# A change to a kernel

A Trainium2 kernel in raw Bass. Each change is traced through the code before it is run; then its result is given, and at the end why.

## The inputs

From the reference program:

~~~python
kernel_name = 'mk_metaformer_d4_conv_nhwc256_r4_f9f41d'
~~~

The reference program's inputs, by name, type and shape:

~~~text
x: float32 [2, 16, 16, 64]
L0_conv_in_proj_w: float32 [64, 256]
L0_conv_conv_w: float32 [128, 128, 3, 3]
L0_conv_conv_b: float32 [128]
L0_conv_xproj_w: float32 [192, 128]
L0_conv_dt_w: float32 [4, 128, 16]
L0_conv_dt_b: float32 [4, 128]
L0_conv_A_logs: float32 [4, 128, 16]
L0_conv_Ds: float32 [4, 128]
L0_conv_out_proj_w: float32 [128, 64]
L0_ffn_Wr: float32 [64, 8]
L0_ffn_br: float32 [8]
L0_ffn_ln_g: float32 [8, 64]
L0_ffn_ln_b: float32 [8, 64]
L0_ffn_W1: float32 [8, 64, 256]
L0_ffn_b1: float32 [8, 256]
L0_ffn_W2: float32 [8, 256, 64]
L0_ffn_b2: float32 [8, 64]
L1_conv_qkv_w: float32 [192, 64]
L1_conv_qkv_b: float32 [192]
L1_conv_proj_w: float32 [64, 64]
L1_conv_proj_b: float32 [64]
L1_conv_rpb: float32 [8, 13, 13]
L1_ffn_Wg: float32 [64, 8]
L1_ffn_bg: float32 [8]
L1_ffn_W1: float32 [8, 64, 256]
L1_ffn_b1: float32 [8, 256]
L1_ffn_W2: float32 [8, 256, 64]
L1_ffn_b2: float32 [8, 64]
L2_conv_W1: float32 [64, 16]
L2_conv_b1: float32 [16]
L2_conv_W2: float32 [16, 36]
L2_conv_b2: float32 [36]
L2_ffn_gate_w: float32 [64, 8]
L2_ffn_gate_b: float32 [8]
L2_ffn_w1: float32 [8, 64, 256]
L2_ffn_b1: float32 [8, 256]
L2_ffn_w2: float32 [8, 256, 64]
L2_ffn_b2: float32 [8, 64]
L3_conv_W: float32 [64, 64]
L3_ffn_gate_w: float32 [64, 16]
L3_ffn_gate_b: float32 [16]
L3_ffn_w1: float32 [16, 64, 128]
L3_ffn_w2: float32 [16, 64, 128]
L3_ffn_w3: float32 [16, 128, 64]
~~~

## The kernel

This version passes the check below. Parts that the changes do not touch are left out, as marked.

~~~python
from contextlib import ExitStack
import concourse.bass as bass
from concourse import mybir
import numpy as np
ALU = mybir.AluOpType
ACT = mybir.ActivationFunctionType
F32 = mybir.dt.float32
BF16 = mybir.dt.bfloat16
X_AXIS = mybir.AxisListType.X
P = 128
BATCH, SIDE, CH = 2, 16, 64
TOKENS = BATCH * SIDE * SIDE
TB = TOKENS // P
HALVES = P // CH
# ... lines 15 to 17 left out
INNER, STATE, RANK, DIRS = 128, 16, 16, 4
# ... lines 19 to 21 left out
SEQ = SIDE * SIDE
PARTS = 3
PAIRS_PER_DIR = GROUPS * PER_GROUP // 2
PAIRS = DIRS * PAIRS_PER_DIR
# ... lines 26 to 29 left out
KEYS = KEY_ROWS * SIDE
KEY_HALF = KEYS // 2
# ... lines 32 to 35 left out
TAP_BLOCKS = [(0, 1), (4, 5), (6, 7), (3, 2), (8,)]
CAPACITY = 80
E_OF = [8, 8, 8, 16]
# ... lines 39 to 45 stand in the diff
LOG_C2, LOG_C1, LOG_C0 = 0.32755528, -1.5263569653, 3.0529197377
def build(nc, d, out):
    ctx = ExitStack()
    with ctx:
        def sb(name, shape, dt=F32):
            return ctx.enter_context(nc.sbuf_tensor(name, shape, dt))
        def sem(name):
            return ctx.enter_context(nc.semaphore(name))
        ps = ctx.enter_context(nc.psum_tensor("ps", [P, 8, BANK], F32))
        def bank(i):
            return ps[:, i, :]
        def decay_banks(i):
            return ps[:, 2 * (i % 2):2 * (i % 2) + 2, :]
        def gate_bank(j):
            return 5 if j == 2 else 1 + 2 * (j % 2)
        def turn_bank(n, image):
            return bank((0, 5 if n % 2 else 1)[image])
# ... lines 63 to 83 left out
        def col(name, i=0):
            o = COLS_AT[name][0] + i
            return cols[:, o:o + 1]
# ... lines 87 to 89 left out
        def row(name):
            o, n = ROWS_AT[name]
            return rows[:, o:o + n]
        x = sb("x", [P, 9, TB, CH])
        xn = sb("xn", [P, TB, HALVES * CH])
        xt = sb("xt", [P, TOKENS])
        stats = sb("stats", [P, TB, 6])
        mv = sb("mv", [P, TB, 2])
# ... lines 98 to 103 stand in the diff
        aneg = sb("aneg", [P, 64])
        w_out = sb("w_out", [P, CH])
        idle = sb("idle", [P, 512], BF16)
# ... lines 107 to 118 left out
        def view(at, n):
            return arena[:, at:at + n]
# ... lines 121 to 129 left out
        w_xdt = view(28544, DIRS * P)[0:RANK].rearrange("p (k c) -> p k c", k=DIRS)
        w_dt = view(29056, DIRS * P)[0:RANK].rearrange("p (k c) -> p k c", k=DIRS)
        w_fdt = view(29568, DIRS * P).rearrange("p (k c) -> p k c", k=DIRS)
        d_mix = view(30080, 2 * P).rearrange("p (k c) -> p k c", k=2)
        alog = view(30592, P)[0:64]
# ... lines 135 to 155 stand in the diff
        sm = view(5120, 16 * KEYS).rearrange("p (r k) -> p r k", r=16)
        pr = view(7936, 16 * KEYS).rearrange("p (r k) -> p r k", r=16)
        pt = view(23688, 4 * 512)[0:KEY_HALF].rearrange("p (r l) -> p r l", r=4)
        vz = view(26248, 2048)[0:KEY_HALF].rearrange("p (u h c) -> p u h c", u=8, h=HEADS)
        at = view(28296, 1024).rearrange("p (a l) -> p a l", a=2)
# ... lines 161 to 163 left out
        lg = sb("lg", [P, 64]); dl = sb("dl", [P, 64]); c1 = sb("c1", [P, 64]); oh1 = sb("oh1", [P, 64])
# ... lines 165 to 174 left out
        load = {n: sem("l_" + n) for n in LOADS}
        dve_step, pool_step = sem("dve_step"), sem("pool_step")
        var_ready, rstd_ready, ln_ready = sem("var_ready"), sem("rstd_ready"), sem("ln_ready")
        xt_padded, w_i2_padded = sem("xt_padded"), sem("w_i2_padded")
        xt_ps, xt_sb, resid = sem("xt_ps"), [sem("xt_sb_act"), sem("xt_sb_dve")], sem("resid")
        zeroed = sem("zeroed")
        zmax_ready, square_ready, log_at_ready = sem("zmax_ready"), sem("square_ready"), sem("log_at_ready")
        half_c1_set = sem("half_c1_set")
        prep_ps, fdt_ps, aexp_ready, aneg_ready = sem("prep_ps"), sem("fdt_ps"), sem("aexp_ready"), sem("aneg_ready")
        fdt_sb, bias_seen, w1_scaled = sem("fdt_sb"), sem("bias_seen"), sem("w1_scaled")
        xi_ps, z_ps, xp_ready, conv_ps, u0_ready = sem("xi_ps"), sem("z_ps"), sem("xp_ready"), sem("conv_ps"), sem("u0_ready")
        zs_ready = sem("zs_ready")
# ... lines 187 to 199 stand in the diff
        gated_ready, proj_ps = sem("gated_ready"), sem("proj_ps")
        logits, gap, gap_act, w_ready, wt_ps, wt_sb = (sem(n) for n in ("logits", "gap", "gap_act", "w_ready", "wt_ps", "wt_sb"))
        hid_ps, hid_ready, y_ready, wb_ps, wb_sb, comb = (sem(n) for n in ("hid_ps", "hid_ready", "y_ready", "wb_ps", "wb_sb", "comb"))
        acc_ready, out_ps, gate_ready = sem("acc_ready"), sem("out_ps"), sem("gate_ready")
        oh_ready, count_ps = sem("oh_ready"), sem("count_ps")
        bias_ready = sem("bias_ready")
        qk_ps, v_ps, q_sb, k_sb, v_sb = (sem(n) for n in ("qk_ps", "v_ps", "q_sb", "k_sb", "v_sb"))
        score, masked, negmax, prob, pt_ps, pt_sb, pv = (sem(n) for n in ("score", "masked", "negmax", "prob", "pt_ps", "pt_sb", "pv"))
        inverse, normed, apr_ps = (sem(n) for n in ("inverse", "normed", "apr_ps"))
        at_sb = [sem("at_sb_dve"), sem("at_sb_act")]
        ih_ps, ih_sb, pad_ready, wq_ps, prod_ready, inv_ps = (sem(n) for n in ("ih_ps", "ih_sb", "pad_ready", "wq_ps", "prod_ready", "inv_ps"))
        stored = sem("stored")
        block = ctx.enter_context(nc.Block())
        def high(v2d):
            return v2d.bitcast(BF16).rearrange("p (l two) -> p l two", two=2)[:, :, 1]
        def tiles(v, n=TB):
            return v.rearrange("p (t e) -> p t e", t=n)
        def spread_last(v, n):
            return v.unsqueeze(2).to_broadcast([v.shape[0], v.shape[1], n])
        def probs_copy(eng, h, g):
# ... lines 220 to 222 left out
            src, dst = bank(5 + g)[0:KEY_HALF], pt[:, 2 * (h % 2) + g]
            if g == 0:
                eng.activation(dst, src, ACT.Copy).then_inc(pt_sb[0], 1)
            else:
                eng.tensor_copy(dst, src).then_inc(pt_sb[1], 1)
        pt_sb = [sem("pt_sb_act"), sem("pt_sb_dve")]
        qz_ready = [sem("qz_ready_dve"), sem("qz_ready_act")]
# ... lines 230 to 233 left out
        def delta_u(eng, k):
# ... lines 235 to 238 left out
            eng.tensor_tensor(dd[:, k, 1], dd[:, k, 0], u[:, k], ALU.mult).then_inc(u_made(k)[0], 1)
        def u_made(k):
            return delta_u_ready[k // 2], k % 2 + 1
        def lost(eng, k):
            eng.wait_ge(z1_ready, k + 1)
            eng.tensor_tensor(z1[k], zmax[:, k], z1[k], ALU.subtract).then_inc(lost_ready, 1)
        def log1p(eng, k):
# ... lines 246 to 248 left out
            eng.tensor_tensor(z1[k], z1[k], dd[:, k, 1], ALU.add).then_inc(log1p_ready[on], 1)
        def part(eng, k, r):
# ... lines 251 to 257 left out
            src = (dd[:, k] if r == 0 else res[:, k % 2, 0]).rearrange("p v l -> p (v l)")
# ... lines 259 to 262 left out
        def _(sp):
            def get(name, dst, src):
                sp.dma_start(dst, src).then_inc(load[name], 16)
# ... lines 266 to 269 left out
            get("alog", alog, d["alog"])
            get("w_xdt", w_xdt, d["w_xdt"])
            get("w_dt", w_dt, d["w_dt"])
            get("w_conv", w_conv, d["w_conv"])
# ... lines 274 to 280 stand in the diff
            get("w2_0", w2[0], d["w2_0"])
            get("rpb", bias[:], d["rpb"])
            get("w_qk", w_qk[:], d["w_qk"])
            get("w_v", w_v[:], d["w_v"])
            get("w_pr", w_pr[:], d["w_pr"])
            get("w_i1", w_i1[:], d["w_i1"])
# ... lines 287 to 300 stand in the diff
        @block.gpsimd
        def _(pool):
            def rsqrt(n):
                w = 2 if n == 1 else 1
                pool.wait_ge(var_ready, n + 1)
                pool.tensor_tensor(rstd[:, 0:w], ve[:, 0:w], mhalf[:, 0:w], ALU.pow).then_inc(rstd_ready, 1)
            pool.memset(mhalf[:], -0.5).then_inc(pool_step, 1)
            pool.memset(idle[:], 0.0).then_inc(pool_step, 1)
            pool.memset(xt[:], 0.0).then_inc(xt_padded, 1)
            pool.memset(xp, 0.0).then_inc(zeroed, 1)
            pool.memset(log_from[:], LOG_FROM).then_inc(zeroed, 1)
            pool.memset(half_c1[:], LOG_C1 / 2).then_inc(half_c1_set, 1)
# ... lines 313 to 319 stand in the diff
                if i == 0:
                    pool.wait_ge(bc_sb, 2)
                elif i % PAIRS_PER_DIR == 0:
                    pool.wait_ge(bc_sb, 2 * k + 2)
                if i >= HC_SLOTS:
                    pool.wait_ge(sum_done, (i - HC_SLOTS) // 2 + 1)
                pool.wait_ge(scan_done, i + 1)
                c_all = bc[:, k, 1].unsqueeze(1).to_broadcast([P, 2, 2 * SEQ])
                pool.tensor_tensor(hc[:, i % HC_SLOTS], states[i % 4], c_all, ALU.mult).then_inc(hc_done, 1)
# ... lines 329 to 333 left out
                    delta_u(pool, {9: 2, 13: 3}[i])
                if i in (4, 10, 18):
# ... lines 336 to 371 stand in the diff
                        w = pr[:, TB * (h % 4):TB * (h % 4) + TB]
                        pool.tensor_tensor(w, w, spread_last(rrec[:, TB * h:TB * h + TB], KEYS), ALU.mult).then_inc(normed, 1)
        @block.scalar
        def _(act):
            act.wait_ge(xt_padded, 1)
            def turned(n):
# ... lines 378 to 387 stand in the diff
            act.activation(zs, bank(2), ACT.Silu).then_inc(zs_ready, 1)
            act.wait_ge(load["cols"], 16)
            act.wait_ge(conv_ps, 1)
            act.activation(u[:, 0], bank(3), ACT.Silu, bias=col("conv_b")).then_inc(u0_ready, 1)
            act.preload_act_table_set("natural_log_exp_and_others")
            act.wait_ge(zeroed, 2)
            act.activation(log_at[:], log_from[:], ACT.Ln, bias=1.0).then_inc(log_at_ready, 1)
            def bc_copy(q):
# ... lines 396 to 398 left out
                act.activation(bc[:, q // 2, q % 2], bank(7), ACT.Copy).then_inc(bc_sb, 1)
            def log_of(k):
                act.wait_ge(zmax_ready, k + 1)
                act.activation(dd[:, k, 1], zmax[:, k], ACT.Ln, bias=1.0).then_inc(log_ready, 1)
            def square(k):
                act.wait_ge(zmin_ready, k + 1)
                act.activation(z_[k], zmin[k], ACT.Square, bias=half_c1[:]).then_inc(square_ready, 1)
            for k in range(DIRS):
                act.wait_ge(dts_ps, k + 1)
                act.activation(dd[:, k, 1], bank(k), ACT.Abs, bias=col("dt_b", k)).then_inc(abs_ready, 1)
                act.wait_ge(abs_ready, k + 1)
                act.activation(z_[k], dd[:, k, 1], ACT.Exp, scale=-1.0).then_inc(z_ready, 1)
                act.activation(dd[:, k, 0], bank(k), ACT.Relu, bias=col("dt_b", k)).then_inc(relu_ready, 1)
                if k == 0:
                    log_of(0)
                if k == 2:
                    act.wait_ge(rev_ps, 1)
                    act.activation(u[:, 1], bank(5), ACT.Copy).then_inc(u_back_ready, 1)
                if k == 1:
# ... lines 418 to 421 left out
                    act.activation(aneg[:], aexp[:], ACT.Copy, scale=-1.0).then_inc(aneg_ready, 1)
            bc_copy(1)
            act.wait_ge(half_c1_set, 1)
            for i in range(PAIRS):
# ... lines 426 to 428 left out
                for s, (g, m) in enumerate(pair_tiles[i]):
# ... lines 430 to 432 left out
                    act.activation(a, a, ACT.Exp, scale=aneg[:, q:q + 1]).then_inc(exp_done, 1)
                if i == 0:
                    act.activation(grid(u[:, 3]), columns_first(u[:, 1]), ACT.Copy).then_inc(u_back_ready, 1)
                if i in (1, 4, 5):
                    log_of({1: 1, 4: 2, 5: 3}[i])
# ... lines 438 to 447 stand in the diff
                    act.wait_ge(hid_ps, base + j + 1)
                    if j >= RING:
                        act.wait_ge(y_ready, base_w + (j - RING) // 4 + 1)
                    p, q = divmod(j, 4)
# ... lines 452 to 477 stand in the diff
            act.wait_ge(b1f_ready, 1)
            experts(0, ACT.Gelu)
# ... lines 480 to 482 left out
            act.activation(qf, bank(1), ACT.Identity, bias=col("q_b")).then_inc(q_sb, 1)
            act.wait_ge(q_sb, 1)
            for h in range(1, HEADS, 2):
                act.activation(qz[:, h], qf, ACT.Copy, scale=head_mask[:, h:h + 1]).then_inc(qz_ready[1], 1)
# ... lines 487 to 497 left out
            act.activation(at[:, 1], bank(7), ACT.Copy).then_inc(at_sb[1], 1)
            act.preload_act_table(ACT.Gelu)
            turned(3)
# ... lines 501 to 507 stand in the diff
                           xt[0:CH].rearrange("p (b h w) -> p b h w", b=2, h=SIDE), ACT.Copy).then_inc(pad_ready, 1)
# ... lines 509 to 519 stand in the diff
            for j in range(16):
                act.wait_ge(hid_ps, 48 + j + 1)
                if j >= 2:
                    act.wait_ge(hid_ready, 48 + j - 1)
                act.activation(gate[:, j % 2], bank(gate_bank(j)), ACT.Silu).then_inc(gate_ready, 1)
                if j == 2:
                    act.wait_ge(gap, 4)
                    act.activation(th[:], m2[:], ACT.Tanh, scale=-0.5).then_inc(gap_act, 1)
# ... lines 528 to 532 left out
        def _(pe):
# ... lines 534 to 546 left out
            def turned(n):
                for side in range(2):
                    pe.wait_ge(xt_sb[side], n + 1)
            def got(*names):
                for n in names:
                    pe.wait_ge(load[n], 16)
# ... lines 553 to 563 left out
            pe.matmul(bank(1), w_in[:, 0:INNER], xt[:], start=True, stop=True).then_inc(xi_ps, 1)
            pe.matmul(bank(2), w_in[:, INNER:], xt[:], start=True, stop=True).then_inc(z_ps, 1)
# ... lines 566 to 588 left out
            dts(3)
            pe.wait_ge(diag_ready, 1)
# ... lines 591 to 604 stand in the diff
                k = i // PAIRS_PER_DIR
                whole = dd[:, k, v] if part == 0 else res[:, k % 2, part - 1, v]
                return high(whole)
            def spread_part(i, v, part):
                done = []
                for s, (g, m) in enumerate(pair_tiles[i]):
                    rows_ = slice(32 * g, 32 * g + 32)
                    src = in_parts(i, v, part)[rows_]
                    if v == 0:
                        src = src.rearrange("p (b l) -> p b l", b=2)[:, :, 1:SEQ]
# ... lines 615 to 624 left out
            def split_known(i, v):
                k, first = divmod(i, PAIRS_PER_DIR)
# ... lines 627 to 645 left out
            def sum_states(q):
                for i in (2 * q, 2 * q + 1):
                    if i < PAIRS - HC_ON_DVE:
                        pe.wait_ge(hc_done, i + 1)
                    else:
                        pe.wait_ge(hc_last, i + 1 - (PAIRS - HC_ON_DVE))
# ... lines 652 to 654 left out
                last.then_inc(sum_done, 1)
# ... lines 656 to 658 left out
            pe.wait_ge(first_cols_zero, 1)
# ... lines 660 to 675 left out
            pe.wait_ge(mul_done, PAIRS)
# ... lines 677 to 682 left out
            last.then_inc(proj_ps, 1)
            def experts(f):
# ... lines 685 to 695 stand in the diff
                    last = pe.matmul(bank(7)[:, t * e_n:(t + 1) * e_n], xt[:, t * P:(t + 1) * P], wr[f][:], start=True, stop=True)
                last.then_inc(logits, 1)
# ... lines 698 to 741 stand in the diff
                        if between and q == per // 2:
                            weights(p)
                        j = per * p + q
                        blk = 4 * p + 2 * (q % 2) + q // 2 if f < 3 else j
                        pe.wait_ge(hid_ready, base + j + 1)
                        o = CH * (q % 2)
                        last = pe.matmul(ps[o:o + CH, 5 + p % 2, :], w2[f][:, blk], hid[:, j % RING],
                                         start=(q < 2), stop=(q >= per - 2), skip_group_check=True)
                    last.then_inc(y_ready, 1)
                def weights_turn():
                    pe.wait_ge(w_ready, f + 1)
                    for t in range(TB):
                        last = pe.transpose(bank(7).bitcast(BF16)[0:PARTS * e_n, t * P:(t + 1) * P],
                                            wp[:, t, 0:PARTS * e_n], ident16)
# ... lines 756 to 761 stand in the diff
                    pe.matmul(bank(7), spread_w[e_n][0:PARTS * e_n, p], wt[0:PARTS * e_n, :], start=True, stop=True).then_inc(wb_ps, 1)
                hidden(0)
                if f == 2:
                    pe.wait_ge(oh_ready, 1)
                    for t in range(TB):
                        for t2 in range(t + 1):
# ... lines 768 to 783 stand in the diff
                              start=(t == 0), stop=False, skip_group_check=True)
                pe.wait_ge(comb, base_w + pairs)
                for t in range(TB):
                    last = pe.matmul(bank(0)[:, t * CH:(t + 1) * CH], tmp[:, (pairs - 1) % 2, t * P:(t + 1) * P], stack_i,
# ... lines 788 to 793 left out
            for a in range(2):
                pe.matmul(bank(1 + a), w_qk[:, a], xt[:], start=True, stop=True).then_inc(qk_ps, 1)
# ... lines 796 to 879 left out
        def _(dve):
# ... lines 881 to 886 left out
            def link(ins):
                mark(ins)
                settle()
            def norm(n):
                src = x[:, n]
# ... lines 892 to 901 left out
                if n == 1:
                    link(dve.tensor_scalar(ve[:, 0], mv[:, :, 1], EPS[n], None, ALU.add))
                    link(dve.reciprocal(sq[:], ve[:, 0]))
                    link(dve.tensor_tensor(sq[:], sq[:], mv[:, :, 1], ALU.mult))
                    dve.tensor_scalar(ve[:, 1], sq[:], EPS[1], None, ALU.add).then_inc(var_ready, 1)
                else:
# ... lines 908 to 923 stand in the diff
            norm(0)
            dve.wait_ge(zeroed, 1)
# ... lines 926 to 941 left out
            def bounded(k):
                dve.wait_ge(z_ready, k + 1)
                dve.tensor_scalar(zmax[:, k], z_[k], LOG_FROM, None, ALU.max).then_inc(zmax_ready, 1)
                dve.tensor_scalar(zmin[k], z_[k], LOG_FROM, None, ALU.min).then_inc(zmin_ready, 1)
                dve.wait_ge(zmax_ready, k + 1)
                dve.tensor_scalar(z1[k], zmax[:, k], 1.0, -1.0, ALU.add, ALU.add).then_inc(z1_ready, 1)
# ... lines 948 to 958 left out
            def delta(k):
# ... lines 960 to 964 left out
                dve.scalar_tensor_tensor(out=dd[:, k, 0], in0=z_[k], scalar=LOG_C2, in1=z1[k],
                                         op0=ALU.mult, op1=ALU.add).then_inc(delta_ready, 1)
# ... lines 967 to 972 left out
            def first_rests(v):
                for r in range(2):
                    if r:
                        dve.wait_ge(rest0_ready[v], 1)
                    src = dd[:, 0, v] if r == 0 else res[:, 0, 0, v]
                    dve.tensor_tensor(res[:, 0, r, v], src, high(src), ALU.subtract).then_inc(rest0_ready[v], 1)
# ... lines 979 to 983 left out
            def times_b(i):
# ... lines 985 to 990 left out
                dve.tensor_tensor(states[i % 4], ps[:, 4:6, :], b_all, ALU.mult).then_inc(mul_done, 1)
            times_b(0)
            for i in range(PAIRS):
# ... lines 994 to 999 left out
                dve.tensor_tensor_scan(h, decay_banks(i).rearrange("p s l -> p (s l)"), h,
                                       0.0, ALU.mult, ALU.add).then_inc(scan_done, 1)
# ... lines 1002 to 1010 left out
            for i in range(PAIRS - HC_ON_DVE, PAIRS):
                dve.wait_ge(scan_done, i + 1)
                dve.wait_ge(sum_done, (i - HC_SLOTS) // 2 + 1)
                dve.tensor_tensor(hc[:, i % HC_SLOTS], states[i % 4], c_all, ALU.mult).then_inc(hc_last, 1)
            dve.wait_ge(bias_seen, 1)
            dve.tensor_tensor(b1f[:], bank(7)[:, 0:16], colv("b1_0"), ALU.add).then_inc(b1f_ready, 1)
            dve.wait_ge(sum_done, PAIRS // 2)
            dve.wait_ge(zs_ready, 1)
            dve.tensor_tensor(gated, bank(6), zs, ALU.mult).then_inc(gated_ready, 1)
            def add(n, src, sem_, count):
                dve.wait_ge(sem_, count)
# ... lines 1022 to 1033 stand in the diff
                        gate_mul(j)
            def router(f):
                e_n = E_OF[f]
# ... lines 1037 to 1043 stand in the diff
                                              op0=ALU.is_ge, op1=ALU.mult))
                link(dve.tensor_reduce(i1[:], tiles(c1[:, 0:n]), X_AXIS, ALU.max))
                gate_muls(f, 0, 1)
# ... lines 1047 to 1059 left out
                else:
                    link(dve.scalar_tensor_tensor(out=d2[:, 0:n], in0=oh1[:, 0:n], scalar=-BIG, in1=dl[:, 0:n],
                                                  op0=ALU.mult, op1=ALU.add))
                    dve.tensor_reduce(m2[:], tiles(d2[:, 0:n]), X_AXIS, ALU.max).then_inc(gap, 1)
# ... lines 1064 to 1080 left out
                dve.tensor_tensor(wp[:, :, 2 * e_n:3 * e_n], r3, wp[:, :, e_n:2 * e_n], ALU.subtract).then_inc(w_ready, 1)
                dve.wait_ge(wt_ps, f + 1)
                dve.tensor_copy(wt[0:PARTS * e_n, :], bank(7).bitcast(BF16)[0:PARTS * e_n, 0:TOKENS]).then_inc(wt_sb, 1)
            def combine(f, p):
                base_w, pairs = 4 * f, E_OF[f] // 2
                dve.wait_ge(wb_sb, base_w + p + 1)
                dve.wait_ge(y_ready, base_w + p + 1)
                o = acc if p == 0 else tmp[:, p % 2]
                b2 = col(f"b2_{f}", p) if f < 3 else 0.0
                dve.scalar_tensor_tensor(out=o, in0=bank(5 + p % 2), scalar=b2, in1=wb[:, p],
                                         op0=ALU.add, op1=ALU.mult).then_inc(comb, 1)
                if 0 < p < pairs - 1:
                    dve.wait_ge(comb, base_w + p + 1)
# ... lines 1094 to 1098 left out
            def finish(f):
# ... lines 1100 to 1110 left out
                dve.tensor_tensor(x[:, n + 1], x[:, n], nan_a.rearrange("p (t c) -> p t c", t=TB), ALU.add).then_inc(resid, 1)
# ... lines 1112 to 1118 left out
            dve.tensor_scalar(kf, bank(2), col("k_b"), None, ALU.add).then_inc(k_sb, 1)
            dve.wait_ge(q_sb, 1)
            for h in range(0, HEADS, 2):
# ... lines 1122 to 1128 stand in the diff
            xb = nan_a.rearrange("p (t c) -> p t c", t=TB)
            mark(dve.tensor_tensor(xb, x[:, 2], pr_b, ALU.add))
            dve.wait_ge(bias_ready, 2)
# ... lines 1132 to 1134 left out
            for h in range(HEADS):
                for t in range(TB):
# ... lines 1137 to 1141 left out
                    dve.tensor_tensor_reduce(sm[:, unit % 16], bank(1 + (unit // 2) % 4)[:, o:o + KEYS], bias[:, t % 2, h],
                                             1.0, -3.0e38, ALU.add, ALU.max, mx[:, unit:unit + 1]).then_inc(masked, 1)
# ... lines 1144 to 1153 left out
            probs_copy(dve, HEADS - 2, 1)
            probs_copy(dve, HEADS - 1, 1)
            dve.wait_ge(apr_ps, 1)
# ... lines 1157 to 1163 stand in the diff
            finish(1)
# ... lines 1165 to 1171 stand in the diff
            for r, taps in enumerate(TAP_BLOCKS):
                dve.wait_ge(wq_ps, r + 1)
                whole = len(taps) == 2 and taps[1] == taps[0] + 1
                for half, tap in enumerate(taps[:1] if whole else taps):
                    dy, dx = divmod(tap, 3)
                    rows_ = slice(0, P) if whole else slice(CH * half, CH * half + CH)
                    dx -= half
                    last = dve.tensor_tensor(grid(prod[rows_, r]), grid(bank(2 + r)[rows_]),
                                             xpp[rows_, :, dy:dy + SIDE, dx:dx + SIDE], ALU.mult)
# ... lines 1181 to 1187 stand in the diff
            finish(2)
# ... lines 1189 to 1195 stand in the diff
                    dve.wait_ge(y_ready, 12 + (j - RING) // 2 + 1)
                dve.tensor_tensor(hid[:, j % RING], gate[:, j % 2], bank(gate_bank(j) + 1), ALU.mult).then_inc(hid_ready, 1)
# ... lines 1198 to 1205 left out
    at, o = {}, 0
    for n, s in sizes:
        at[n] = (o, s)
# ... lines 1209 to 1211 left out
                            ("tap_sum", 5 * CH), ("window", 2 * KEYS), ("head_mask", HEADS), ("rank8", TB * 8), ("rank16", TB * 16)])
C16_AT, C16_COLS = _places([("ident", P), ("tri", P), ("ones", P), ("spread", PER_GROUP * P),
# ... lines 1214 to 1220 stand in the diff
ARENA = 27136 + (HC_SLOTS + 2) * 1024
def scan_order():
    return np.arange(INNER)
# ... lines 1224 to 1226 left out
        for half, tap in enumerate(taps):
# ... lines 1228 to 1260 left out
        for part in range(P // 32):
# ... lines 1262 to 1264 left out
    for e_n in (8, 16):
# ... lines 1266 to 1271 left out
def lay_out(a):
# ... lines 1273 to 1281 left out
    half = xproj.shape[0] // 2
    o["w_xdt"] = np.stack([xproj[half * (k // 2) + RANK * (k % 2):][:RANK] for k in range(DIRS)], 1)
    o["w_dt"] = a["L0_conv_dt_w"].transpose(2, 0, 1)
    o["w_bc"] = np.stack([np.stack([np.tile(xproj[half * (k // 2) + 2 * RANK + 2 * STATE * v + STATE * (k % 2):][:STATE].T, (1, TILE_CH))
                                    for v in range(2)], 1) for k in range(DIRS)], 1)
# ... lines 1287 to 1296 stand in the diff
    i, key = np.arange(P)[:, None], np.arange(KEYS)
    o["rpb"] = np.zeros((P, 2, HEADS, KEYS), np.float32)
# ... lines 1299 to 1303 left out
        token, at = np.nonzero(near)
# ... lines 1305 to 1314 left out
    of = np.where(rows < 0, 0, rows // (TAPS * CH // INV_GROUPS) * TAPS + rows % TAPS)
# ... lines 1316 to 1320 left out
    c["ds"][:] = a["L0_conv_Ds"].T
    c["ds"][:, 1::2] = c["ds"][::-1, 1::2]
    for f, n in enumerate(("L0_ffn_b1", "L1_ffn_b1", "L2_ffn_b1")):
        c[f"b1_{f}"][:] = a[n].reshape(16, P).T
# ... lines 1325 to 1332 stand in the diff
    return {n: np.ascontiguousarray(v) for n, v in o.items()}
def kernel(**inputs):
# ... lines 1335 to 1344 left out
~~~

## The check

Each version is built for the chip and then run in the instruction-level simulator with its race detector on. The run must end, and the outputs must be finite and agree with the reference within bounds. A version can fail by a data race, a semaphore race, a deadlock, NaN or inf, wrong values, a read of memory that it has not written, or a refusal by the build. The simulator fills memory that was never written with NaN and refuses most reads of bytes that still belong to an earlier tile. The race detector takes semaphore waits and drains, with what follows from them, as order. Queue order serves between TensorE's matmuls and transposes, except in the row-tile case below; on another engine it does not order a compute instruction's write after an earlier compute instruction's read, whatever the distance. It also counts as data races, when nothing orders them, two engines on one PSUM bank and 32-partition quadrant, reads included; two matmuls from different row tiles of one tiling mode into one bank and quadrant; and two Pool instructions in which different Q7 cores both read or both write the same 16 partitions, the cores being counted from each operand's start partition. A wait on an engine's compute instruction covers its earlier compute instructions. Most reads of SBUF or PSUM bytes last written under another tensor's name are refused, padding included.

## Change 1, to the kernel above

~~~diff
--- before.py
+++ after.py
@@ -39,7 +39,6 @@
 LN_OF_FFN = [1, 3, 5, 7]
 EPS = [1e-6, 1e-5, 1e-6, 1e-5, 1e-6, 1e-5, 1e-6, 1e-5]
 RING = 8
-W1_CHUNKS = [(1, 0), (2, 0), (3, 0), (3, 2048)]
 HC_ON_DVE = 1
 WARM_NORM = [0, 23, 17, 13, 17, 17, 23, 17]
 LOG_FROM = 2.0 ** -6
@@ -98,6 +97,7 @@
         ve = sb("ve", [P, 2, TB])
         rstd = sb("rstd", [P, 2, TB])
         sq = sb("sq", [P, TB])
+        unscale = sb("unscale", [P, TB])
         mhalf = sb("mhalf", [P, 2, TB])
         w_bc = sb("w_bc", [P, DIRS, 2, P])
         aexp = sb("aexp", [P, 64])
@@ -135,21 +135,15 @@
         hc = view(27136, HC_SLOTS * 1024).rearrange("p (b s l) -> p b s l", b=HC_SLOTS, s=2)
         z_ = [view(25088, 512)] + [sb(f"z_{k}", [P, 512])[:] for k in range(1, DIRS)]
         z1 = [view(30720, 512)] + [sb(f"z1_{k}", [P, 512])[:] for k in range(1, DIRS)]
-        zmax = view(14848, 2048).rearrange("p (k l) -> p k l", k=DIRS)
-        zmin = [view(16896, 512)] + [xn.rearrange("p t c -> p (t c)"), xt[:], sb("zmin_3", [P, 512])[:]]
+        zmax = view(15360, 2048).rearrange("p (k l) -> p k l", k=DIRS)
+        zmin = [view(17408, 512)] + [xn.rearrange("p t c -> p (t c)"), xt[:], sb("zmin_3", [P, 512])[:]]
         gated = view(2560, 512)
         hid = view(0, RING * 512).rearrange("p (r l) -> p r l", r=RING)
         wb = view(4096, 4096).rearrange("p (q l) -> p q l", q=8)
         acc = view(8192, 512)
         tmp = view(8704, 1024).rearrange("p (r l) -> p r l", r=2)
         gate = view(9728, 1024).rearrange("p (r l) -> p r l", r=2)
-        w1 = sb("w1_0", [P, 16 * P])[:]
-        w1_parts = {1: [view(o, 1024).bitcast(BF16) for o in (11264, 12288)],
-                    2: [view(o, 1024).bitcast(BF16) for o in (13312, 14336)],
-                    3: [view(o, 2048).bitcast(BF16) for o in (15360, 17408)]}
-        stage = view(29320, 2048)
-        x_rest = view(31368, 512)
-        x_last = view(31880, 512)
+        w1 = [sb("w1_0", [P, 8 * P])[:], view(11264, 1024), view(12288, 1024), view(13312, 2048)]
         w2 = [sb("w2_0", [P, 16, CH])[:]] + [view(19456 + 1024 * f, 1024).rearrange("p (b c) -> p b c", c=CH) for f in range(3)]
         qf, kf = view(0, 512), view(512, 512)
         qz = view(1024, 4096).rearrange("p (h l) -> p h l", h=HEADS)
@@ -187,13 +181,11 @@
         rev_ps, u_ready, dts_ps, delta_ready = sem("rev_ps"), sem("u_ready"), sem("dts_ps"), sem("delta_ready")
         delta_u_ready, rest_ready = [sem("delta_u_dve"), sem("delta_u_pool")], sem("rest_ready")
         abs_ready, z_ready, log_ready, z1_ready = sem("abs_ready"), sem("z_ready"), sem("log_ready"), sem("z1_ready")
-        w_staged, w_rest, w_split = sem("w_staged"), sem("w_rest"), sem("w_split")
-        x_rest_ready, x_last_ready, x_twice = sem("x_rest_ready"), sem("x_last_ready"), sem("x_twice")
         zmin_ready, u_back_ready = sem("zmin_ready"), sem("u_back_ready")
         b1f_ready, hc_last = sem("b1f_ready"), sem("hc_last")
         lost_ready, log1p_ready, relu_ready = sem("lost_ready"), [sem("log1p_dve"), sem("log1p_pool")], sem("relu_ready")
         bc_ps, bc_sb, diag_ready = sem("bc_ps"), sem("bc_sb"), sem("diag_ready")
-        first_cols_zero = sem("first_cols_zero")
+        first_cols_zero, bias_half = sem("first_cols_zero"), sem("bias_half")
         rest0_ready = [sem("delta_rest"), sem("delta_u_rest")]
         dspread, uspread, exp_done = sem("dspread"), sem("uspread"), sem("exp_done")
         mul_done, scan_done, hc_done, sum_done = sem("mul_done"), sem("scan_done"), sem("hc_done"), sem("sum_done")
@@ -274,7 +266,7 @@
             get("w_bc", w_bc[:], d["w_bc"])
             get("c16", c16[:], d["c16"])
             get("rows", rows[:], d["rows"].partition_broadcast(P))
-            get("w1_0", w1[CH:P, :], d["w1_0"])
+            get("w1_0", w1[0], d["w1_0"])
             get("w_out", w_out[:], d["w_out"])
             for f in range(4):
                 get(f"wr_{f}", wr[f][:], d[f"wr_{f}"])
@@ -287,14 +279,11 @@
             sp.wait_ge(w_i2_padded, 1)
             get("w_i2", w_i2[0:INV_HID + 1], d["w_i2"])
             get("w_pt", w_pt[:], d["w_pt"])
+            for f in range(1, 4):
+                get(f"w1_{f}", w1[f], d[f"w1_{f}"])
             sp.wait_ge(sum_done, PAIRS // 2)
-            for c, (f, first) in enumerate(W1_CHUNKS):
-                if c:
-                    sp.wait_ge(w_split, 2 * c)
-                for half in range(2):
-                    sp.dma_start(stage[CH * half:CH * half + CH], d[f"w1_{f}"][:, first:first + 2048]).then_inc(w_staged, 16)
-                if f > c:
-                    get(f"w2_{f}", w2[f], d[f"w2_{f}"])
+            for f in range(1, 4):
+                get(f"w2_{f}", w2[f], d[f"w2_{f}"])
             sp.wait_ge(resid, 8)
             sp.dma_start(out.rearrange("(t p) c -> p t c", p=P), x[:, 8]).then_inc(stored, 16)
             sp.wait_ge(stored, 16)
@@ -313,7 +302,6 @@
             pool.wait_ge(pool_step, 1)
             rsqrt(0)
             pool.memset(w_i2[:], 0.0).then_inc(w_i2_padded, 1)
-            pool.memset(w1[0:CH, :], 0.0).then_inc(zeroed, 1)
             lost(pool, 0)
             for i in range(PAIRS - HC_ON_DVE):
                 k = i // PAIRS_PER_DIR
@@ -336,36 +324,22 @@
                     part(pool, {4: 1, 10: 2, 18: 3}[i], 0)
                 if i in (5, 11, 19):
                     part(pool, {5: 1, 11: 2, 19: 3}[i], 1)
-            def weight_rest(c, step):
-                if step == 0:
-                    pool.wait_ge(w_staged, 32 * (c + 1))
-                else:
-                    pool.wait_ge(w_split, 2 * c + 1)
-                w = stage[CH:P]
-                pool.tensor_tensor(w, w, high(w), ALU.subtract).then_inc(w_rest, 1)
-                pool.wait_ge(w_rest, 2 * c + step + 1)
-            rsqrt(1)
-            pool.wait_ge(rstd_ready, 2)
-            weight_rest(0, 0)
+            pool.wait_ge(hc_last, HC_ON_DVE)
             pool.wait_ge(load["rpb"], 16)
             pool.wait_ge(load["c32"], 16)
             for q in range(2):
                 outside = window[:, q].unsqueeze(1).to_broadcast([P, HEADS, KEYS])
                 pool.tensor_tensor(bias[:, q], bias[:, q], outside, ALU.add).then_inc(bias_ready, 1)
+            rsqrt(1)
+            pool.wait_ge(sum_done, PAIRS // 2)
             pool.wait_ge(bias_ready, 2)
-            weight_rest(0, 1)
-            pool.wait_ge(sum_done, PAIRS // 2)
             pool.memset(view(22528, 2 * PAD * PAD), 0.0).then_inc(zeroed, 1)
             pool.memset(ih, 1.0).then_inc(zeroed, 1)
+            pool.wait_ge(zeroed, 4)
+            pool.memset(view(26248, 2048)[0:KEY_HALF], 0.0).then_inc(zeroed, 1)
             pool.wait_ge(zeroed, 5)
-            pool.memset(view(26248, 2048)[0:KEY_HALF], 0.0).then_inc(zeroed, 1)
-            pool.wait_ge(zeroed, 6)
             for n in range(2, 8):
                 rsqrt(n)
-                if 3 <= n <= 5:
-                    pool.wait_ge(rstd_ready, n + 1)
-                    weight_rest(n - 2, 0)
-                    weight_rest(n - 2, 1)
                 if n == 2:
                     for h in range(HEADS):
                         pool.wait_ge(inverse, h + 1)
@@ -378,10 +352,6 @@
                 m = P if n % 2 else CH
                 act.wait_ge(xt_ps, 2 * n + 1)
                 act.activation(xt[0:m, 0:SEQ], turn_bank(n, 0)[0:m, 0:SEQ], ACT.Copy).then_inc(xt_sb[0], 1)
-                if n in (3, 5, 7):
-                    act.activation(x_last[CH:P, 0:SEQ], turn_bank(n, 0)[CH:P, 0:SEQ], ACT.Copy).then_inc(x_twice, 1)
-                    act.wait_ge(xt_sb[1], n + 1)
-                    act.activation(x_last[CH:P, SEQ:], turn_bank(n, 1)[CH:P, 0:SEQ], ACT.Copy).then_inc(x_twice, 1)
             act.preload_act_table(ACT.Silu)
             turned(0)
             act.wait_ge(z_ps, 1)
@@ -438,10 +408,6 @@
                     square({1: 1, 4: 2, 5: 3}[i])
                 if k < DIRS - 1 and ii in (3, 5):
                     bc_copy(2 * (k + 1) + (ii == 5))
-            def weight_split(c, step):
-                f, first = W1_CHUNKS[c]
-                act.wait_ge(w_rest, 2 * c + step + 1)
-                act.activation(w1_parts[f][step][:, first:first + 2048], high(stage), ACT.Copy).then_inc(w_split, 1)
             def experts(f, func):
                 base, base_w = 16 * f, 4 * f
                 for j in range(16):
@@ -452,26 +418,23 @@
                     blk = 4 * p + 2 * (q % 2) + q // 2
                     b1 = b1f[:, blk:blk + 1] if f == 0 else col(f"b1_{f}", blk)
                     act.activation(hid[:, j % RING], bank(1 + j % 4), func, bias=b1).then_inc(hid_ready, 1)
-                    if f < 2 and j in (4, 12):
-                        weight_split(f, j // 12)
-                    if f == 2 and j == 6:
-                        weight_split(3, 0)
                     if f == 2 and j == 1:
                         act.wait_ge(gap, f + 1)
                         act.activation(ex[:, 0:32], dl[:, 0:32], ACT.Exp).then_inc(gap_act, 1)
                     if j == 2 and f < 2:
                         act.wait_ge(gap, f + 1)
                         act.activation(th[:], m2[:], ACT.Tanh, scale=-0.5).then_inc(gap_act, 1)
-                    if j % 4 == 3 and j > 3:
-                        weight_copy(base_w, p - 1)
+                    if j in (11, 13):
+                        weight_copy(base_w, (j - 11) // 2)
+                weight_copy(base_w, 2)
                 weight_copy(base_w, 3)
             def weight_copy(base_w, p):
                 act.wait_ge(wb_ps, base_w + p + 1)
                 act.activation(wb[:, p], bank(7), ACT.Copy).then_inc(wb_sb, 1)
             act.wait_ge(bias_seen, 1)
-            for e in range(8):
-                o = w1[CH:P, 2 * e * P:(2 * e + 2) * P]
-                last = act.activation(o, o, ACT.Copy, scale=col("ln_g", e)[CH:P])
+            for p in range(4):
+                o = w1[0][:, 2 * p * P:(2 * p + 2) * P]
+                last = act.activation(o, o, ACT.Copy, scale=col("ln_g", p))
             last.then_inc(w1_scaled, 1)
             act.preload_act_table(ACT.Gelu)
             turned(1)
@@ -501,7 +464,7 @@
             experts(1, ACT.Gelu)
             act.preload_act_table(ACT.Exp)
             turned(4)
-            act.wait_ge(zeroed, 5)
+            act.wait_ge(zeroed, 4)
             act.wait_ge(xt_sb[0], 5)
             act.wait_ge(xt_sb[1], 5)
             act.activation(xpp[0:CH, :, 1:SIDE + 1, 1:SIDE + 1],
@@ -509,11 +472,8 @@
             act.wait_ge(ih_ps, 1)
             act.activation(ih[0:INV_HID], bank(1)[0:INV_HID], ACT.Identity,
                            bias=col("b_i1")[0:INV_HID]).then_inc(ih_sb, 1)
-            weight_split(2, 0)
-            weight_split(2, 1)
             turned(5)
             experts(2, ACT.Relu)
-            weight_split(3, 1)
             act.preload_act_table(ACT.Silu)
             turned(6)
             turned(7)
@@ -591,14 +551,24 @@
             for a in range(2):
                 pe.matmul(bank(6), d_mix[:, a], u[:, 2 * a], start=(a == 0), stop=False, skip_group_check=True)
             bc_mm(1)
+            def w1_block(f, blk):
+                p, q = divmod(blk, 4)
+                half, o = (q // 2, (2 * p + q % 2) * P) if f < 3 else (blk // 16, blk % 16 * P)
+                return w1[f][CH * half:CH * half + CH, o:o + P]
             def bias_blocks(n):
                 if n == 0:
                     got("w1_0", "cols")
-                    pe.wait_ge(zeroed, 3)
                     pe.wait_ge(bc_sb, 2 * DIRS)
-                for blk in range(4 * n, 4 * n + 4):
-                    last = pe.matmul(bank(7)[:, blk:blk + 1], w1[:, blk * P:(blk + 1) * P], col("ln_b", blk // 2),
+                half = n // 2
+                if n == 2:
+                    pe.wait_ge(bias_half, 1)
+                for q in range(4):
+                    p = 2 * (n % 2) + q // 2
+                    blk = 4 * p + 2 * half + q % 2
+                    last = pe.matmul(bank(7)[:, blk:blk + 1], w1_block(0, blk), col("ln_b", p)[CH * half:CH * half + CH],
                                      start=True, stop=True)
+                if n == 1:
+                    last.then_inc(bias_half, 1)
                 if n == 3:
                     last.then_inc(bias_seen, 1)
             def in_parts(i, v, part):
@@ -685,11 +655,7 @@
                 n, e_n = LN_OF_FFN[f], E_OF[f]
                 pairs = e_n // 2
                 base, base_w = 16 * f, 4 * f
-                got(f"wr_{f}", f"w2_{f}")
-                if f == 0:
-                    got("w1_0")
-                else:
-                    pe.wait_ge(w_split, (0, 2, 4, 8)[f])
+                got(f"wr_{f}", f"w2_{f}", f"w1_{f}")
                 turn(n)
                 turned(n)
                 for t in range(TB):
@@ -698,44 +664,22 @@
                 if f == 0:
                     pe.wait_ge(w1_scaled, 1)
                 per = 16 // pairs
-                def products(wanted):
-                    for part in range(PARTS):
-                        if part == 1:
-                            pe.wait_ge(x_rest_ready, f)
-                        if part == 2:
-                            pe.wait_ge(x_last_ready, f)
-                            pe.wait_ge(x_twice, 2 * f)
-                        for b, blk in wanted:
-                            last = pe.matmul(bank(b), w1_parts[f][part // 2][:, blk * P:(blk + 1) * P],
-                                             high((xt[:], x_rest, x_last)[part]), start=(part == 0), stop=(part == PARTS - 1),
-                                             skip_group_check=True)
-                            if part == PARTS - 1 and (f < 3 or blk >= 16):
-                                last.then_inc(hid_ps, 1)
                 def hidden(p):
-                    if f and p == 0:
-                        if f < 3:
-                            products([(1 + q, 2 * (q % 2) + q // 2) for q in range(4)])
-                        else:
-                            products([(1 + 2 * j + h, 16 * h + j) for j in range(2) for h in range(2)])
-                        return
-                    for q in range(per):
+                    for q in range(0, per, 2 if f < 3 else 1):
                         j = per * p + q
                         if f < 3:
                             if j >= 4:
-                                pe.wait_ge(hid_ready, base + j - 3)
-                            blk = 4 * p + 2 * (q % 2) + q // 2
-                            if f:
-                                products([(1 + j % 4, blk)])
-                            else:
-                                pe.matmul(bank(1 + j % 4), w1[:, blk * P:(blk + 1) * P], xt[:], start=True, stop=True)\
-                                  .then_inc(hid_ps, 1)
+                                pe.wait_ge(hid_ready, base + j - 2)
+                            blk = 4 * p + q // 2
+                            pe.matmul(bank(1 + j % 4), w1_block(f, blk), xt[0:CH], start=True, stop=True).then_inc(hid_ps, 1)
+                            pe.matmul(bank(2 + j % 4), w1_block(f, blk + 2), xt[CH:P], start=True, stop=True).then_inc(hid_ps, 1)
                         else:
                             if j > 2:
                                 pe.wait_ge(hid_ready, base + j - 1)
-                            products([(gate_bank(j), j), (gate_bank(j) + 1, 16 + j)])
+                            pe.matmul(bank(gate_bank(j)), w1_block(f, j), xt[0:CH], start=True, stop=True)
+                            pe.matmul(bank(gate_bank(j) + 1), w1_block(f, 16 + j), xt[CH:P], start=True, stop=True)\
+                              .then_inc(hid_ps, 1)
                 def down(p, between=False):
-                    if p == 0:
-                        weights_turn()
                     if p >= 2:
                         pe.wait_ge(comb, base_w + p - 1)
                     for q in range(per):
@@ -756,6 +700,7 @@
                     last.then_inc(wt_ps, 1)
                 def weights(p):
                     if p == 0:
+                        weights_turn()
                         pe.wait_ge(wt_sb, f + 1)
                     else:
                         pe.wait_ge(wb_sb, base_w + p)
@@ -768,16 +713,27 @@
                             last = pe.matmul(bank(0)[:, t * 8:t * 8 + 8], tri16 if t2 == t else ones16,
                                              oh16[:, t2 * 8:t2 * 8 + 8], start=(t2 == 0), stop=(t2 == t))
                     last.then_inc(count_ps, 1)
-                lag = 0 if f < 3 else 1
-                for p in range(1, pairs):
-                    hidden(p)
-                    if p - 1 - lag >= 0:
-                        down(p - 1 - lag)
-                        weights(p - 1 - lag)
-                for p in range(pairs - 1 - lag, pairs):
-                    down(p, between=(p == pairs - 1))
-                    if p < pairs - 1:
-                        weights(p)
+                if f < 3:
+                    hidden(1)
+                    down(0)
+                    hidden(2)
+                    down(1)
+                    weights(0)
+                    hidden(3)
+                    weights(1)
+                    down(2)
+                    weights(2)
+                    down(3, between=True)
+                else:
+                    for p in range(1, pairs):
+                        hidden(p)
+                        if p >= 2:
+                            down(p - 2)
+                            weights(p - 2)
+                    for p in range(pairs - 2, pairs):
+                        down(p, between=(p == pairs - 1))
+                        if p < pairs - 1:
+                            weights(p)
                 pe.wait_ge(acc_ready, f + 1)
                 for t in range(TB):
                     pe.matmul(bank(0)[:, t * CH:(t + 1) * CH], acc[:, t * P:(t + 1) * P], stack_i,
@@ -908,16 +864,15 @@
                     dve.tensor_scalar(ve[:, 0], mv[:, :, 1], EPS[n], None, ALU.add).then_inc(var_ready, 1)
                 dve.wait_ge(rstd_ready, n + 1)
                 if n == 1:
-                    link(dve.tensor_tensor(rstd[:, 1], rstd[:, 0], rstd[:, 1], ALU.mult))
+                    link(dve.tensor_tensor(rstd[:, 0], rstd[:, 0], rstd[:, 1], ALU.mult))
                 for t in range(TB):
-                    w = 2 if n in (3, 5, 7) else 1
+                    w = 2 if n % 2 else 1
                     last = dve.tensor_scalar(xn[:, t, 0:w * CH].rearrange("p (w c) -> p w c", c=CH),
                                              src[:, t].unsqueeze(1).to_broadcast([P, w, CH]),
                                              mv[:, t, 0:1], rstd[:, 0, t:t + 1], ALU.subtract, ALU.mult)
-                    if n == 1:
-                        last = dve.tensor_scalar(xn[:, t, CH:P], src[:, t], mv[:, t, 0:1], rstd[:, 1, t:t + 1],
-                                                 ALU.subtract, ALU.mult)
                     last.then_inc(ln_ready, 1)
+                if n == 1:
+                    link(dve.tensor_tensor(unscale[:], ve[:, 1], rstd[:, 1], ALU.mult))
                 m = P if n % 2 else CH
                 dve.wait_ge(xt_ps, 2 * n + 2)
                 dve.tensor_copy(xt[0:m, SEQ:], turn_bank(n, 1)[0:m, 0:SEQ]).then_inc(xt_sb[1], 1)
@@ -1022,12 +977,6 @@
                 dve.tensor_tensor(x[:, n + 1], x[:, n], src.rearrange("p (t c) -> p t c", t=TB), ALU.add)\
                    .then_inc(resid, 1)
             add(0, bank(1)[:, 0:TB * CH], proj_ps, 1)
-            def split_input(f):
-                dve.wait_ge(xt_sb[0], LN_OF_FFN[f] + 1)
-                dve.wait_ge(xt_sb[1], LN_OF_FFN[f] + 1)
-                dve.tensor_tensor(x_rest, xt[:], high(xt[:]), ALU.subtract).then_inc(x_rest_ready, 1)
-                dve.wait_ge(x_rest_ready, f)
-                dve.tensor_tensor(x_last[0:CH], x_rest[0:CH], high(x_rest[0:CH]), ALU.subtract).then_inc(x_last_ready, 1)
             def gate_muls(f, *blocks):
                 if f == 3:
                     for j in blocks:
@@ -1037,7 +986,11 @@
                 n = TB * e_n
                 dve.wait_ge(load["rows"], 16)
                 dve.wait_ge(logits, f + 1)
-                link(dve.tensor_tensor(lg[:, 0:n], bank(7)[:, 0:n], row(f"br_{f}"), ALU.add))
+                if f == 0:
+                    link(dve.tensor_tensor(tiles(lg[:, 0:n]), tiles(bank(7)[:, 0:n]), spread_last(unscale[:], e_n), ALU.mult))
+                    link(dve.tensor_tensor(lg[:, 0:n], lg[:, 0:n], row(f"br_{f}"), ALU.add))
+                else:
+                    link(dve.tensor_tensor(lg[:, 0:n], bank(7)[:, 0:n], row(f"br_{f}"), ALU.add))
                 link(dve.tensor_reduce(m1[:], tiles(lg[:, 0:n]), X_AXIS, ALU.max))
                 link(dve.tensor_tensor(tiles(dl[:, 0:n]), tiles(lg[:, 0:n]), spread_last(m1[:], e_n), ALU.subtract))
                 link(dve.scalar_tensor_tensor(out=c1[:, 0:n], in0=dl[:, 0:n], scalar=0.0, in1=rank_of[e_n],
@@ -1122,7 +1075,7 @@
                 dve.tensor_scalar(qz[:, h], qf, head_mask[:, h:h + 1], None, ALU.mult).then_inc(qz_ready[0], 1)
             dve.wait_ge(v_ps, 1)
             v_b = row("v_b")[0:KEY_HALF].unsqueeze(1).to_broadcast([KEY_HALF, 8, CH])
-            dve.wait_ge(zeroed, 6)
+            dve.wait_ge(zeroed, 5)
             dve.tensor_tensor(vz[:, :, :, 0:HEAD_CH], bank(5)[0:KEY_HALF].rearrange("p (u h c) -> p u h c", u=8, h=HEADS),
                               v_b.rearrange("p u (h c) -> p u h c", h=HEADS), ALU.add).then_inc(v_sb, 1)
             pr_b = row("pr_b").unsqueeze(1).to_broadcast([P, TB, CH])
@@ -1157,7 +1110,6 @@
             settle()
             dve.tensor_tensor(x[:, 3], xb, bank(1)[:, 0:256].rearrange("p (t c) -> p t c", t=TB), ALU.add).then_inc(resid, 1)
             norm(3)
-            split_input(1)
             router(1)
             for p in range(4):
                 combine(1, p)
@@ -1165,7 +1117,7 @@
             norm(4)
             dve.wait_ge(xt_sb[0], 5)
             dve.wait_ge(xt_sb[1], 5)
-            dve.wait_ge(zeroed, 5)
+            dve.wait_ge(zeroed, 4)
             dve.tensor_copy(xpp[CH:P, :, 1:SIDE + 1, 0:SIDE],
                             xt[0:CH].rearrange("p (b h w) -> p b h w", b=2, h=SIDE)).then_inc(pad_ready, 1)
             dve.wait_ge(pad_ready, 2)
@@ -1181,7 +1133,6 @@
                 last.then_inc(prod_ready, 1)
             add(4, bank(7)[:, 0:256], inv_ps, 1)
             norm(5)
-            split_input(2)
             router(2)
             for p in range(4):
                 combine(2, p)
@@ -1189,7 +1140,6 @@
             norm(6)
             add(6, bank(1)[:, 0:256], proj_ps, 2)
             norm(7)
-            split_input(3)
             def gate_mul(j):
                 dve.wait_ge(gate_ready, j + 1)
                 if j >= RING:
@@ -1214,7 +1164,7 @@
                             ("spread_w8", 4 * P), ("spread_w16", 8 * P)])
 COLS_AT, COLS_N = _places([("conv_b", 1), ("dt_b", 4), ("ds", 4), ("b1_0", 16), ("b1_1", 16), ("b1_2", 16),
                            ("b2_0", 4), ("b2_1", 4), ("b2_2", 4), ("q_b", 1), ("k_b", 1), ("b_i1", 1),
-                           ("ln_g", 8), ("ln_b", 8)])
+                           ("ln_g", 4), ("ln_b", 4)])
 ROWS_AT, ROWS_N = _places([("br_0", 32), ("br_1", 32), ("br_2", 32), ("br_3", 64), ("v_b", CH), ("pr_b", CH)])
 LOADS = ["x", "c32", "c16", "cols", "rows", "w_in", "alog", "w_xdt", "w_dt", "w_conv", "w_bc", "w_out", "rpb",
          "w_qk", "w_v", "w_pr", "w_i1", "w_i2", "w_pt"] + [f"{a}_{f}" for a in ("w1", "w2", "wr") for f in range(4)]
@@ -1287,10 +1237,10 @@
     o["alog"] = a["L0_conv_A_logs"][:, scan_order()].reshape(64, P)
     o["w_out"] = a["L0_conv_out_proj_w"][scan_order()]
     for f, n in enumerate(("L0_ffn_W1", "L1_ffn_W1", "L2_ffn_w1")):
-        o[f"w1_{f}"] = a[n].transpose(1, 0, 2).reshape(CH, -1)
+        o[f"w1_{f}"] = np.concatenate([a[n][half::2].transpose(1, 0, 2).reshape(CH, -1) for half in range(2)], 0)
         w = a[n[:-2] + ("W2" if f < 2 else "w2")]
         o[f"w2_{f}"] = w.reshape(16, P, CH).transpose(1, 0, 2)
-    o["w1_3"] = np.concatenate([a["L3_ffn_" + n].transpose(1, 0, 2).reshape(CH, -1) for n in ("w1", "w2")], 1)
+    o["w1_3"] = np.concatenate([a["L3_ffn_" + n].transpose(1, 0, 2).reshape(CH, -1) for n in ("w1", "w2")], 0)
     o["w2_3"] = a["L3_ffn_w3"].transpose(1, 0, 2)
     for f, n in enumerate(("L0_ffn_Wr", "L1_ffn_Wg", "L2_ffn_gate_w", "L3_ffn_gate_w")):
         o[f"wr_{f}"] = rows_to(a[n])
@@ -1325,8 +1275,8 @@
         c[f"b2_{f}"][:] = a[n[:-1] + "2"].reshape(4, P).T
     c["q_b"][:, 0], c["k_b"][:, 0] = np.tile(qkv_b[0:CH], 2), np.tile(qkv_b[CH:2 * CH], 2)
     c["b_i1"][:INV_HID, 0] = a["L2_conv_b1"]
-    c["ln_g"][CH:] = a["L0_ffn_ln_g"].T
-    c["ln_b"][CH:] = a["L0_ffn_ln_b"].T
+    for n in ("ln_g", "ln_b"):
+        c[n][:] = a["L0_ffn_" + n].reshape(4, P).T
     o["cols"] = np.concatenate(list(c.values()), 1)
     r = [np.tile(a[n], TB) for n in ("L0_ffn_br", "L1_ffn_bg", "L2_ffn_gate_b", "L3_ffn_gate_b")]
     o["rows"] = np.concatenate([*r, qkv_b[2 * CH:], a["L1_conv_proj_b"]])
~~~

### Trace

1. Hunks in order.
- `W1_CHUNKS` goes; `unscale` [P, TB] is added.
- `zmax` moves to 15360..17408 and `zmin[0]` to 17408..17920. `w1` becomes four tiles: an SBUF tensor, 11264, 12288 and 13312..15360. `stage`, `x_rest`, `x_last` go.
- Six split semaphores go; `bias_half` comes.
- SP loads `w1_1..3` before its `sum_done` wait and `w2_1..3` after it.
- Pool loses a `zeroed` memset and the weight splits; its tail is reordered.
- ACT loses copies; `weight_copy` moves; the scaling runs over four blocks.
- PE: `w1_block` at half rows, `bias_blocks` in two halves, paired `hidden`, new `down`/`weights` order.
- DVE: `norm(1)` writes one value to both halves, and the router rescales.
- Host: `w1_*`, `ln_g`, `ln_b` relaid.

2. Host layout against `w1_block`. For f<3, half h holds experts h, h+2, ..., 256 columns each. Block 6 gives p=1, q=2, half 1, o=2P: expert index 1 of the odd ones, expert 3, first block. Block 6 of the old order is expert 3 (6//2). Block 13: p=3, q=1, half 0, o=7P: expert 6, second block. Both match. For f=3, blocks 0..15 are the top half (`w1`) and 16..31 the bottom (`w2`). `ln_g` reshaped (4, P) puts expert 2p in rows 0..63 and 2p+1 in 64..127, so `scale=col("ln_g", p)` over 256 columns fits.

3. `hidden`, f<3. q=0: blk 4p and 4p+2; q=2: 4p+1 and 4p+3. ACT uses `4 * p + 2 * (q % 2) + q // 2`: 4p, 4p+2, 4p+1, 4p+3. Equal. Banks at j=4: 1 and 2, last held by j=0,1; the wait is base+2, so both are read. j=6: base+4, banks 3 and 4. j=14: base+12, which covers j=10,11. No reader is overrun.

4. Do two row tiles share a bank? Row 0 goes to banks 1 and 3, row 64 to 2 and 4. For f=3, row 0 takes `gate_bank(j)` (1, 3, 5) and row 64 the next one (2, 4, 6). Concurrent pairs hold separate banks. Only the second matmul of f=3 increments `hid_ps`; the skill page on TensorE says matmuls complete in program order, so the first is covered.

5. Bank 7 in `bias_blocks` does take both row tiles. n=0 covers blocks 0,1,4,5; n=1 8,9,12,13; n=2 2,3,6,7; n=3 10,11,14,15. The n=1 end increments `bias_half`, and n=2 begins with `pe.wait_ge(bias_half, 1)`. That completion wait orders the halves. Each column is a single start/stop matmul, so clearing the bits harms nothing (the PSUM page of the Trainium skill: bits, not data). Operands start at the same partition, 0 or 64.

6. Scaling of `w1[0]` on ACT follows `bias_seen`, so the bias matmuls have read it. `w1_scaled` on the last ACT instruction covers the earlier ones, and PE waits for it before `hidden(0)`.

7. Algebra of `norm(1)`. `rstd[:, 0]` becomes rstd0·rstd1, and `link` settles before use. `unscale` = ve1·ve1^-0.5 = 1/rstd1. `ve[:, 1]` was written before `var_ready`, which Pool waited on before `rstd_ready`, which DVE waits on. Pool's later `rsqrt` writes only column 0 and follows a later `var_ready`. The router multiplies [P,4,8] by [P,4] spread to 8, then adds the bias, each linked; one PSUM input. Would rows 64..127 of `wr_0` spoil it? `rows_to` is left out, but the passing version fed rows 0..63 the router input and rows 64..127 the different LN result through that same `wr_0`, so its nonzero rows belong to the router half.

8. `zeroed` counts now: `xp` 1, `log_from` 2, pad 3, `ih` 4, `vz` 5. Waits are 1, 2, 4, 4, 4, 5, 5; the PE wait for 3 went along with its memset. Every number reaches the right instruction.

9. Pool tail. `hc_last` comes from DVE's last `hc` multiply, which waits on `sum_done` from earlier pairs, all of whose Pool work precedes. `rsqrt(1)` waits for `var_ready` 2, reached after `proj_ps`; nothing in that chain needs the bias addition. DVE reads `bias` only after `bias_ready` 2. No cycle.

10. `weights` order for f<3, run from the start. ACT does j=0..7 freely; `down(0)` needs `hid_ready` 4, then `hidden(2)` waits 6 and 8. ACT j=8..11 waits `y_ready` 1: `down(0)` is ahead of `hidden(2)`. `down(1)` needs 8, gives `y_ready` 2. `weights(0)` calls `weights_turn`, waiting on `w_ready`; the router's ACT step sits at j=1 or 2, long past. ACT after j=11 waits `wb_ps` 1. PE's `hidden(3)` waits 10 and 12, both available. `weights(1)` waits `wb_sb` 1. ACT j=12, 13, then copy 1 on `wb_ps` 2: issued after `hidden(3)`. `down(2)` needs comb 1: `wb_sb` 1 and `y_ready` 1. `weights(2)` needs `wb_sb` 2; copy 2 follows j=15. `down(3)` needs comb 2, and its inner `weights(3)` needs `wb_sb` 3. All progress, and each rewrite of bank 7 follows a completed read.

11. f=2: the count matmuls still come after `hidden(0)`, which supplies j=1, where ACT handles `gap` 3. f=3: `weights_turn` now follows `down(0)` rather than preceding it. `down(0)` needs `hid_ready` 50; `hidden(2)` already required 52, so that wait is met. Bank 5 of j=2 is free because j=4 waited for base+3.

12. Early DMA into 11264..15360. Could the scan be using it? Printed scan-time views there were only `zmax`, moved to 15360 exactly where `w1[3]` ends. Printed later views stop at 10752 (`pr`, `gate`) or begin at 19456. Other arena views (among lines 121 to 129, 161 to 163 and 165 to 174) are left out, so the bytes of 11264..15360 and 17408..17920 cannot be fully checked. PE waits `got(f"w1_{f}")` before reading; those semaphores stand in `LOADS`.

13. Removed waits. `x_twice`, `w_split` and `x_rest_ready` guarded only removed buffers; `turned(n)` still holds PE until both halves of `xt` are written, and the next `xt` write follows `xt_ps`. Every printed use of the deleted names is gone.

14. Weighing. No printed line fails. The riskiest new access printed is the pair of row tiles in bank 7, closed by `pe.wait_ge(bias_half, 1)`. The residual risk is arena overlap in unseen views, a possible race or wrong values. A pass is forecast.

Verdict before the run: it passes the check (chance of passing: 83 in 100).

### Result

The version passed the check. It also gave the right result on a Trainium2 chip.

## Why change 1 passed

A near version failed with a data race:

~~~text
PsumBankConflict: PSUM bank conflict (core 0): PE WRITE(ps) and the earlier PE WRITE(ps) both use PSUM bank 7, partitions 0-31, and nothing orders them: the earlier instruction is PE instruction #388 and engine PE is only synchronized with PE instructions through #371. PSUM collision: two Tensor Engine matmuls from different row tiles (stationary operands at SBUF partitions 0 and 64, tiling mode 64x128) write the same PSUM bank quadrant (partitions 0-127 and 0-127) without ordering. The PE array runs different row tiles of one tiling mode concurrently; on trn2 this is NRT error 1004 (PSUM_COLLISION) at 4 or more fp32 columns per matmul and silently wrong sums at 1-2 columns.
[cut]
~~~

From that version to this one:

~~~diff
--- before.py
+++ after.py
@@ -186,5 +186,5 @@
         lost_ready, log1p_ready, relu_ready = sem("lost_ready"), [sem("log1p_dve"), sem("log1p_pool")], sem("relu_ready")
         bc_ps, bc_sb, diag_ready = sem("bc_ps"), sem("bc_sb"), sem("diag_ready")
-        first_cols_zero = sem("first_cols_zero")
+        first_cols_zero, bias_half = sem("first_cols_zero"), sem("bias_half")
         rest0_ready = [sem("delta_rest"), sem("delta_u_rest")]
         dspread, uspread, exp_done = sem("dspread"), sem("uspread"), sem("exp_done")
@@ -560,9 +560,14 @@
                     got("w1_0", "cols")
                     pe.wait_ge(bc_sb, 2 * DIRS)
+                half = n // 2
+                if n == 2:
+                    pe.wait_ge(bias_half, 1)
                 for q in range(4):
-                    half = q % 2
-                    blk = 4 * n + 2 * half + q // 2
-                    last = pe.matmul(bank(7)[:, blk:blk + 1], w1_block(0, blk), col("ln_b", n)[CH * half:CH * half + CH],
+                    p = 2 * (n % 2) + q // 2
+                    blk = 4 * p + 2 * half + q % 2
+                    last = pe.matmul(bank(7)[:, blk:blk + 1], w1_block(0, blk), col("ln_b", p)[CH * half:CH * half + CH],
                                      start=True, stop=True)
+                if n == 1:
+                    last.then_inc(bias_half, 1)
                 if n == 3:
                     last.then_inc(bias_seen, 1)
~~~

The bias matmuls could most easily have broken. `w1_block` now takes SBUF rows 0..63 or 64..127, and both halves write one-column results into bank 7, partitions 0..127.

The rule, stated by the PSUM page and the message: different row tiles of one tiling mode must not write one bank and quadrant unordered, and TensorE queue order does not separate them.

The near version set `half = q % 2`, so successive matmuls alternated row tiles with no wait between them. Its message names PE writes to bank 7 from partitions 0 and 64 in mode 64x128, with sync only through #371 while the earlier write is #388.

The passing version sets `half = n // 2`. Calls 0 and 1 write blocks 0, 1, 4, 5, 8, 9, 12, 13 from the upper rows; calls 2 and 3 write the other eight. One crossing remains, guarded by `last.then_inc(bias_half, 1)` and `pe.wait_ge(bias_half, 1)`.

In `hidden` the two row tiles never meet in a bank: 1 and 3 against 2 and 4, or 1, 3, 5 against 2, 4, 6 for f = 3. The kernel before the change used all 128 rows for the bias, so it had no row tiles there.

The trace in hindsight. The forecast was right. Every numbered step holds up. Step 5 decided it: it asked about row tiles in bank 7, listed all sixteen blocks and closed on the `bias_half` wait, the guard the near version lacked. It took the calls to run n = 0 to 3; the call sites are left out. Step 4 cleared the banks of `hidden`. Step 12 rested on left-out arena views; the pass shows no faulty overlap in the checked run. Step 7 inferred the rows of `wr_0` without the body of `rows_to`; the correct output, on the chip too, supports it.

To carry over. When a full-height matmul is split into two 64-row halves, check every bank both halves write: separate banks will do, or group the halves and put a completion wait or an explicit drain at each crossing.
